# A change to a kernel

A Trainium2 kernel in raw Bass. Each change is traced through the code before it is run; then its result is given, and at the end why.

## The inputs

The reference program's inputs, by name, type and shape:

~~~text
r_user_rep: float32 [512, 512]
r_indices: int32 [512, 50]
L0_rec_item_embeddings: float32 [12500, 512]
L0_rec_W_fuse: float32 [1024, 512]
L0_rec_b_fuse: float32 [512]
L0_rec_W_proj: float32 [512, 12500]
L0_rec_b_proj: float32 [12500]
~~~

## The kernel

This version passes the check below.

~~~python
from contextlib import ExitStack
import concourse.bass as bass
from concourse import mybir
P = 128
F32 = mybir.dt.float32
F32R = mybir.dt.float32r
I32 = mybir.dt.int32
ALU = mybir.AluOpType
ACT = mybir.ActivationFunctionType
AX_X = mybir.AxisListType.X
ACC_SLOTS = 5
LAPS = 2
TURN = LAPS * ACC_SLOTS
MIN_TURNS = 2
CHUNK = 500
RESIDENT = 8
EARLY = 3
LATE = 6
AHEAD = 2
ROUND_F32 = float(2 ** 23)
def retrieval_scores(nc, user, indices, table, w_fuse, b_fuse, w_proj, b_proj, out):
    B, H = user.shape
    K = indices.shape[1]
    V = table.shape[0]
    TILES = B // P
    HK = H // P
    CHUNKS = V // CHUNK
    LAST = V - 1
    PAD = (K + 7) // 8 * 8
    PAIRS = RESIDENT // 2
    PHASE1 = TILES * RESIDENT
    assert B % P == 0 and H % P == 0 and V % CHUNK == 0 and K % TURN == 0 and TILES == 4 and HK == 4
    assert LATE == RESIDENT - 2 and RESIDENT % 2 == 0 and (CHUNKS - 1) % RESIDENT == 0 and CHUNKS > 2 * RESIDENT
    idx_dram = indices.rearrange("(t p) k -> p t k", p=P)
    user_dram = user.rearrange("(t p) h -> p t h", p=P)
    wf_dram = w_fuse.rearrange("(s k p) n -> s p k n", s=2, p=P)
    bf_dram = b_fuse.rearrange("(k p) -> p k", p=P)
    wp_dram = w_proj.rearrange("(k p) v -> k p v", p=P)
    bp_dram = b_proj.rearrange("(a v) -> a v", a=1)
    out_dram = out.rearrange("(t p) v -> t p v", p=P)
    with ExitStack() as ctx:
        def sb(name, shape, dt=F32):
            return ctx.enter_context(nc.sbuf_tensor(name, shape, dt))
        def sem(name):
            return ctx.enter_context(nc.semaphore(name))
        w_hi = sb("w_hi", [P, RESIDENT, HK, CHUNK], F32R)
        w_lo = sb("w_lo", [P, RESIDENT, HK, CHUNK], F32R)
        w_raw = sb("w_raw", [P, 2, HK, CHUNK])
        f_hi = sb("f_hi", [P, TILES, HK, P], F32R)
        f_lo = sb("f_lo", [P, TILES, HK, P], F32R)
        acc = sb("acc", [P, 2, ACC_SLOTS, H])
        early = sb("early", [P, 2, HK, 512])
        user_t = early[:, 0, :, 0:B]
        wf_user = early[:, 1, :, 0:H]
        bias = early[:, :, :, :].rearrange("p a k n -> p (a k) n")
        bias_rows = bias[0:RESIDENT, RESIDENT - 1, 0:CHUNK]
        user_sb = acc[:, 1, 0:TILES, :]
        wf_ret = sb("wf_ret", [P, HK, H])
        ret_t = sb("ret_t", [P, HK, P])
        last_row = sb("last_row", [P, H])
        bf_col = sb("bf_col", [P, HK])
        out_sb = sb("out_sb", [P, TILES, CHUNK])
        key = out_sb[:, 0, 0:TILES * K].rearrange("p (t k) -> p t k", k=K)
        flags = out_sb[:, 1, 0:TILES * K].rearrange("p (t k) -> p t k", k=K)
        key_left = out_sb[:, 2, 0:2 * K].rearrange("p (a k) -> p a k", k=K)
        ones_row = out_sb[0:1, 3, 0:P]
        ident = sb("ident", [P, P])
        idx = sb("idx", [P, TILES, K], I32)
        key_sorted = sb("key_sorted", [P, PAD])
        rows = sb("rows", [P, TILES, PAD], I32)
        lap_rows = sb("lap_rows", [P, LAPS, ACC_SLOTS], I32)
        n_inner = sb("n_inner", [P, TILES])
        turns_f = sb("turns_f", [1, TILES])
        turns_i = sb("turns_i", [1, TILES], I32)
        n_left = sb("n_left", [P, TILES])
        banks = [ctx.enter_context(nc.psum_tensor(f"bank{i}", [P, 512], F32)) for i in range(8)]
        fused_ps = banks[0:HK]
        tr_ps = banks[4]
        pair_ps = banks[5:7]
        small_ps = banks[7]
        phase2_ps = fused_ps
        idx_landed = sem("idx_landed")
        user_landed = sem("user_landed")
        wf_user_landed = sem("wf_user_landed")
        wf_ret_landed = sem("wf_ret_landed")
        last_landed = sem("last_landed")
        last_spread = sem("last_spread")
        last_ready = sem("last_ready")
        bf_landed = sem("bf_landed")
        w_landed = [[sem(f"w_landed{e}_{k}") for k in range(HK)] for e in range(2)]
        bias_rows_landed = sem("bias_rows_landed")
        bias_spread = sem("bias_spread")
        bias_ready = sem("bias_ready")
        bias_landed = sem("bias_landed")
        out_stored = [sem(f"out_stored{t}") for t in range(TILES)]
        gathered = [[sem(f"gathered{t}_{s}") for s in range(ACC_SLOTS)] for t in range(TILES)]
        lap_rows_set = [sem(f"lap_rows_set{t}") for t in range(TILES)]
        sum_landed = sem("sum_landed")
        gathers_issued = sem("gathers_issued")
        pool_const = sem("pool_const")
        ident_ready = sem("ident_ready")
        ones_ready = sem("ones_ready")
        dve_step = sem("dve_step")
        rows_ready = sem("rows_ready")
        counted = sem("counted")
        counts_moved = sem("counts_moved")
        turns_ready = sem("turns_ready")
        turns_spread = sem("turns_spread")
        user_turned = sem("user_turned")
        user_t_ready = sem("user_t_ready")
        user_fused = sem("user_fused")
        summed = sem("summed")
        ret_turned = sem("ret_turned")
        ret_ready = sem("ret_ready")
        fused = sem("fused")
        f_hi_ready = sem("f_hi_ready")
        f_ready = sem("f_ready")
        hi_ready = sem("hi_ready")
        lo_ready = sem("lo_ready")
        projected = sem("projected")
        evacuated = sem("evacuated")
        def out_slot(t, c):
            return c % TILES if t == 0 else 2 * (t % 2) + c % 2
        def stored_before(t, e):
            return sum(out_slot(u, c) == (e if t == TILES else out_slot(t, e)) for u in range(t) for c in range(RESIDENT))
        def phase2_all(engine, ahead, body):
            step = ahead // 2
            for base in range(PAIRS, CHUNKS // 2, PAIRS):
                for a, b, d in ((0, PAIRS - step, step), (PAIRS - step, PAIRS, step - PAIRS)):
                    inside = min(b, (CHUNKS - 1) // 2 - step - base)
                    if inside > a:
                        with engine.Fori(a, inside) as j:
                            for e in range(2):
                                body(base + j, e, j, j + d)
                    for j in range(max(a, inside), b):
                        for e in range(2):
                            body(base + j, e, j, j + d if 2 * (base + j) + e + ahead < CHUNKS else None)
            body(CHUNKS // 2, 0, 0, None)
        def bias_ps(c):
            return pair_ps[c] if c < 2 else small_ps
        block = ctx.enter_context(nc.Block())
        @block.sync
        def _(sp):
            def load_unit(pair, e, k, wait=True):
                if wait:
                    sp.wait_ge(lo_ready, pair * (2 * HK) + (e - 2) * HK + k + 1)
                sp.dma_start(w_raw[:, e, k, :], wp_dram[k, :, bass.ds((2 * pair + e) * CHUNK, CHUNK)])\
                  .then_inc(w_landed[e][k], 16)
            def load_bias(c, slot):
                sp.dma_start(bias[:, bass.ds(slot, 1), 0:CHUNK],
                             bp_dram[:, bass.ds(c * CHUNK, CHUNK)].unsqueeze(1).to_broadcast([P, 1, CHUNK]))\
                  .then_inc(bias_landed, 16)
            def store(t, c, group, slot):
                sp.wait_ge(evacuated, group + 1)
                sp.dma_start(out_dram[t, :, bass.ds(c * CHUNK, CHUNK)], out_sb[:, slot, :])\
                  .then_inc(out_stored[slot], 16)
            def after_gather(lap, s):
                sp.wait_ge(gathered[0][s], 16 * (lap + 1))
            def load_wf_ret(k):
                sp.dma_start(wf_ret[:, k, :], wf_dram[1, :, k, :]).then_inc(wf_ret_landed, 16)
            sp.dma_start(idx[:], idx_dram).then_inc(idx_landed, 16)
            sp.dma_start(last_row[0:1, :], table[LAST:V, :]).then_inc(last_landed, 16)
            for k in range(HK):
                after_gather(0, k + 1)
                load_unit(0, 0, k, wait=False)
            for k in range(HK):
                after_gather(2 + k // 2, 2 * (k % 2))
                load_wf_ret(k)
            for c in range(1, EARLY + 2):
                if c == 2:
                    sp.wait_ge(user_fused, HK)
                    sp.dma_start(bias_rows, b_proj[0:RESIDENT * CHUNK].rearrange("(c n) -> c n", n=CHUNK))\
                      .then_inc(bias_rows_landed, 16)
                for k in range(HK):
                    load_unit(c // 2, c % 2, k, wait=c >= 2)
            def load_chunk(c):
                for k in range(HK):
                    load_unit(c // 2, c % 2, k)
            for c in range(EARLY + 2, LATE):
                load_chunk(c)
            for c in range(LATE - TILES):
                store(0, c, c, out_slot(0, c))
            sp.wait_ge(gathers_issued, 2)
            for c in range(LATE, RESIDENT):
                load_chunk(c)
                store(0, c - TILES, c - TILES, out_slot(0, c))
            for c in range(RESIDENT - TILES, RESIDENT):
                store(0, c, c, out_slot(0, c))
            for t in range(1, TILES - 1):
                with sp.Fori(0, PAIRS) as j:
                    for e in range(2):
                        store(t, 2 * j + e, t * RESIDENT + 2 * j + e, out_slot(t, e))
            for c in range(RESIDENT, RESIDENT + 2):
                load_chunk(c)
            t = TILES - 1
            for j in range(RESIDENT):
                store(t, j, t * RESIDENT + j, out_slot(t, j))
                load_unit(PAIRS + 1, j // HK, j % HK)
                if j < 2 + AHEAD:
                    if j:
                        sp.wait_ge(bias_landed, 16 * j)
                    load_bias(RESIDENT + j, j)
            def phase2(pair, e, ring, ring_ahead):
                c = 2 * pair + e
                for t in range(TILES):
                    store(t, c, TILES * c + t, t)
                    if ring_ahead is not None:
                        load_unit(pair + 1 + AHEAD // 2, e, t)
                        if t == 0:
                            sp.wait_ge(bias_landed, 16 * (c + AHEAD + 2 - RESIDENT))
                            load_bias(c + AHEAD + 2, 2 * ring_ahead + e)
            phase2_all(sp, AHEAD + 2, phase2)
            for t in range(TILES):
                sp.wait_ge(out_stored[t], 16 * (CHUNKS - RESIDENT + stored_before(TILES, t)))
        @block.gpsimd
        def _(pool):
            nc.gpsimd.memset(ident[:], 0.0).then_inc(pool_const, 1)
            nc.gpsimd.memset(ones_row, 1.0).then_inc(ones_ready, 1)
            pool.wait_ge(pool_const, 1)
            nc.gpsimd.affine_select(out=ident[:], in_=ident[:], compare_op=ALU.not_equal, fill=1.0, base=0,
                                    pattern=[[-1, P]], channel_multiplier=1).then_inc(ident_ready, 1)
            def gather(t, s, column, **how):
                return nc.gpsimd.indirect_dma_start(
                    out=acc[:, t % 2, s, :], out_offset=None, in_=table,
                    in_offset=bass.IndirectOffsetOnAxis(ap=column, axis=0), **how)
            for t in range(TILES):
                pool.wait_ge(rows_ready, 1 if t == 0 else PAD // 8 + t)
                if t == 1:
                    pool.wait_ge(user_turned, HK)
                if t >= 2:
                    pool.wait_ge(ret_turned, t - 1)
                for s in range(ACC_SLOTS):
                    gather(t, s, rows[:, t, s:s + 1]).then_inc(gathered[t][s], 16)
                if t == 0:
                    pool.wait_ge(rows_ready, 2)
                for s in range(ACC_SLOTS):
                    pool.wait_ge(gathered[t][s], 16)
                    gather(t, s, rows[:, t, ACC_SLOTS + s:ACC_SLOTS + s + 1], compute_op=ALU.add)\
                        .then_inc(gathered[t][s], 16)
                if t == 0:
                    pool.wait_ge(turns_ready, 1)
                    pool.wait_ge(rows_ready, PAD // 8)
                turns = pool.value_load(turns_i[0:1, t:t + 1], min_val=MIN_TURNS, max_val=K // TURN)
                with pool.Fori(1, turns) as turn:
                    for lap in range(LAPS):
                        first = (turn * LAPS + lap) * ACC_SLOTS
                        nc.gpsimd.tensor_copy(lap_rows[:, lap, :], rows[:, t, bass.ds(first, ACC_SLOTS)])\
                          .then_inc(lap_rows_set[t], 1)
                        pool.wait_ge(lap_rows_set[t], turn * LAPS + (lap + 1 - LAPS))
                        for s in range(ACC_SLOTS):
                            pool.wait_ge(gathered[t][s], turn * (16 * LAPS) + 16 * lap)
                            pool.sem_inc(sum_landed, 1)
                            gather(t, s, lap_rows[:, lap, s:s + 1], compute_op=ALU.add).then_inc(gathered[t][s], 16)
                pool.sem_inc(gathers_issued, 1)
        @block.scalar
        def _(act):
            def split_hi(pair, e, slot, free=None, units=range(HK)):
                for k in units:
                    act.wait_ge(w_landed[e][k], pair * 16 + 16)
                    if free is not None and k == 0:
                        act.wait_ge(projected, free)
                    nc.scalar.copy(w_hi[:, bass.ds(slot, 1), k, :], w_raw[:, e, k:k + 1, :]).then_inc(hi_ready, 1)
            act.dma_start(user_sb, user_dram).then_inc(user_landed, 16)
            act.dma_start(wf_user, wf_dram[0]).then_inc(wf_user_landed, 16)
            with nc.allow_non_contiguous_dma(reason="512 words, once"):
                act.dma_start(bf_col[:], bf_dram).then_inc(bf_landed, 16)
            for k in range(HK):
                act.wait_ge(user_turned, k + 1)
                nc.scalar.copy(user_t[:, k, :], banks[k][:, :]).then_inc(user_t_ready, 1)
            def spread_bias(c):
                act.wait_ge(bias_spread, c + 1)
                nc.scalar.copy(bias[:, c, 0:CHUNK], bias_ps(c)[:, 0:CHUNK]).then_inc(bias_ready, 1)
            def mean(t):
                act.wait_ge(ret_turned, t + 1)
                if t:
                    act.wait_ge(fused, HK * t)
                nc.scalar.mul(ret_t[:], tr_ps[:, :].rearrange("p (k n) -> p k n", k=HK), 1.0 / K)\
                  .then_inc(ret_ready, 1)
            def fused_hi(t, k):
                act.wait_ge(fused, HK * t + k + 1)
                nc.scalar.activation(f_hi[:, t, k, :], fused_ps[k][:, t * P:(t + 1) * P], ACT.Identity,
                                     bias=bf_col[:, k:k + 1]).then_inc(f_hi_ready, 1)
            act.wait_ge(last_spread, 1)
            nc.scalar.copy(last_row[:], pair_ps[0][:, :]).then_inc(last_ready, 1)
            split_hi(0, 0, 0)
            mean(0)
            act.wait_ge(bf_landed, 16)
            for k in range(HK):
                split_hi(0, 1, 1, units=(k,))
                fused_hi(0, k)
            for c in range(2):
                spread_bias(c)
            for c in range(2, LATE + 1):
                if c == LATE:
                    mean(1)
                split_hi(c // 2, c % 2, c)
                spread_bias(c)
            for k in range(HK):
                split_hi(LATE // 2, 1, LATE + 1, units=(k,))
                fused_hi(1, k)
            spread_bias(LATE + 1)
            for t in range(2, TILES):
                mean(t)
                for k in range(HK):
                    fused_hi(t, k)
            with act.Fori(0, PAIRS) as j:
                for e in range(2):
                    split_hi(j + PAIRS, e, 2 * j + e, 2 * j + (TILES - 1) * RESIDENT + e + 1)
            with act.Fori(0, PAIRS) as j:
                for e in range(2):
                    split_hi(j + 2 * PAIRS, e, 2 * j + e, j * (2 * TILES) + PHASE1 + TILES * (e + 1))
            split_hi(CHUNKS // 2, 0, 0, PHASE1 + TILES * RESIDENT + TILES)
        @block.vector
        def _(dve):
            steps = [0]
            def then(instruction):
                steps[0] += 1
                instruction.then_inc(dve_step, 1)
                dve.wait_ge(dve_step, steps[0])
            def split_lo(e, slot, k, count):
                dve.wait_ge(hi_ready, count)
                nc.vector.tensor_tensor(w_lo[:, bass.ds(slot, 1), k, :], w_raw[:, e, k:k + 1, :],
                                        w_hi[:, bass.ds(slot, 1), k, :].bitcast(F32), ALU.subtract)\
                  .then_inc(lo_ready, 1)
            def sort(t):
                src = key[:, t, :]
                for n in range(PAD // 8):
                    top = key_sorted[:, 8 * n:8 * n + 8]
                    then(nc.vector.max(top, src))
                    if t == 0:
                        nc.vector.tensor_scalar(rows[:, t, 8 * n:8 * n + 8], top, -1.0, float(LAST),
                                                ALU.mult, ALU.add).then_inc(rows_ready, 1)
                    if n < PAD // 8 - 1:
                        rest = key_left[:, n % 2, :]
                        then(nc.vector.match_replace(out=rest, in_to_replace=top, in_values=src, imm_value=0.0))
                        src = rest
                if t:
                    nc.vector.tensor_scalar(rows[:, t, :], key_sorted[:], -1.0, float(LAST), ALU.mult, ALU.add)\
                      .then_inc(rows_ready, 1)
                dve.wait_ge(rows_ready, PAD // 8 + t)
            dve.wait_ge(idx_landed, 16)
            then(nc.vector.tensor_scalar(key, idx[:], 0.0, float(V), ALU.is_lt, ALU.mult))
            then(nc.vector.tensor_tensor(key, key, idx[:], ALU.add))
            then(nc.vector.tensor_scalar(key, key, 0.0, float(LAST), ALU.max, ALU.min))
            then(nc.vector.tensor_scalar(key, key, -1.0, float(LAST), ALU.mult, ALU.add))
            sort(0)
            then(nc.vector.tensor_scalar(flags, key, 0.0, None, ALU.is_gt))
            nc.vector.tensor_reduce(n_inner[:], flags, AX_X, ALU.add).then_inc(counted, 1)
            dve.wait_ge(counts_moved, 1)
            then(nc.vector.tensor_reduce(turns_f[:], small_ps[0:1, :].rearrange("a (t p) -> a t p", p=P), AX_X, ALU.max))
            then(nc.vector.tensor_scalar(turns_f[:], turns_f[:], float(TURN * MIN_TURNS), 1.0 / TURN,
                                         ALU.max, ALU.mult))
            then(nc.vector.tensor_scalar(turns_f[:], turns_f[:], 0.5 - 0.5 / TURN, ROUND_F32, ALU.add, ALU.add))
            then(nc.vector.tensor_scalar(turns_f[:], turns_f[:], ROUND_F32, None, ALU.subtract))
            nc.vector.tensor_copy(turns_i[:], turns_f[:]).then_inc(turns_ready, 1)
            dve.wait_ge(turns_spread, 1)
            then(nc.vector.tensor_scalar(n_left[:], small_ps[:, 0:TILES], -float(TURN), float(K),
                                         ALU.mult, ALU.add))
            def split_chunk(c):
                for k in range(HK):
                    split_lo(c % 2, c, k, HK * c + k + 1)
            for t in range(1, TILES):
                sort(t)
            split_chunk(0)
            def add_up(t, slots):
                if 0 in slots:
                    add_up.turns = dve.value_load(turns_i[0:1, t:t + 1], min_val=MIN_TURNS, max_val=K // TURN)
                    if t == 0:
                        dve.wait_ge(last_ready, 1)
                total = acc[:, t % 2, 0, :]
                for s in slots:
                    dve.wait_ge(gathered[t][s], add_up.turns * (16 * LAPS))
                    if s == 0:
                        then(nc.vector.scalar_tensor_tensor(total, last_row[:], n_left[:, t:t + 1], total,
                                                            ALU.mult, ALU.add))
                    elif s < ACC_SLOTS - 1:
                        then(nc.vector.tensor_tensor(total, total, acc[:, t % 2, s, :], ALU.add))
                    else:
                        nc.vector.tensor_tensor(total, total, acc[:, t % 2, s, :], ALU.add).then_inc(summed, 1)
            def fused_lo(t, k):
                dve.wait_ge(f_hi_ready, HK * t + k + 1)
                nc.vector.scalar_tensor_tensor(f_lo[:, t, k, :], fused_ps[k][:, t * P:(t + 1) * P],
                                               bf_col[:, k:k + 1], f_hi[:, t, k, :].bitcast(F32),
                                               ALU.add, ALU.subtract).then_inc(f_ready, 1)
            def evacuate(ps, group, slot, bias_slot, stored=None):
                dve.wait_ge(projected, group + 1)
                if stored is not None:
                    dve.wait_ge(out_stored[slot], stored)
                nc.vector.tensor_tensor(out_sb[:, slot:slot + 1, :], ps[:, 0:CHUNK].unsqueeze(1),
                                        bias[:, bass.ds(bias_slot, 1), 0:CHUNK], ALU.add).then_inc(evacuated, 1)
            def evacuate_first(c):
                dve.wait_ge(bias_ready, c + 1)
                evacuate(pair_ps[c % 2], c, out_slot(0, c), c, 16 * (c // TILES) if c >= TILES else None)
            def evacuate_pair(t, j, parts=(0, 1)):
                for e in parts:
                    evacuate(pair_ps[e], t * RESIDENT + 2 * j + e, out_slot(t, e), 2 * j + e,
                             16 * (stored_before(t, e) + j))
            add_up(0, range(ACC_SLOTS))
            dve.wait_ge(bf_landed, 16)
            for k in range(HK):
                split_lo(1, 1, k, HK + k + 1)
                fused_lo(0, k)
            split_chunk(2)
            for c in range(LATE - 1):
                evacuate_first(c)
                if c + EARLY < LATE:
                    split_chunk(c + EARLY)
            add_up(1, range(ACC_SLOTS - 1))
            evacuate_first(LATE - 1)
            add_up(1, range(ACC_SLOTS - 1, ACC_SLOTS))
            split_chunk(LATE)
            for k in range(HK):
                split_lo(1, LATE + 1, k, HK * (LATE + 1) + k + 1)
                fused_lo(1, k)
            for c in range(LATE, RESIDENT):
                evacuate_first(c)
            for t in range(1, TILES - 1):
                with dve.Fori(0, PAIRS - 2) as j:
                    evacuate_pair(t, j)
                add_up(t + 1, range(2))
                evacuate_pair(t, PAIRS - 2, (0,))
                add_up(t + 1, range(2, ACC_SLOTS))
                evacuate_pair(t, PAIRS - 2, (1,))
                evacuate_pair(t, PAIRS - 1, (0,))
                for k in range(HK):
                    fused_lo(t + 1, k)
                evacuate_pair(t, PAIRS - 1, (1,))
            for j in range(RESIDENT):
                evacuate_pair(TILES - 1, j // 2, (j % 2,))
                split_lo(j // HK, j // HK, j % HK, HK * RESIDENT + j + 1)
            def phase2(pair, e, ring, ring_ahead):
                c = 2 * pair + e
                dve.wait_ge(bias_landed, 16 * (c - RESIDENT + 1))
                for t in range(TILES):
                    evacuate(phase2_ps[t], TILES * c + t, t, 2 * ring + e,
                             16 * (c - RESIDENT + stored_before(TILES, t)))
                    if ring_ahead is not None:
                        split_lo(e, 2 * ring_ahead + e, t, HK * (c + AHEAD) + t + 1)
            phase2_all(dve, AHEAD, phase2)
        @block.tensor
        def _(pe):
            pe.wait_ge(ident_ready, 1)
            pe.wait_ge(user_landed, 16)
            for k in range(HK):
                for t in range(TILES):
                    m = nc.tensor.transpose(banks[k][:, t * P:(t + 1) * P], user_sb[:, t, k * P:(k + 1) * P], ident[:])
                m.then_inc(user_turned, 1)
            pe.wait_ge(counted, 1)
            for t in range(TILES):
                m = nc.tensor.matmul(small_ps[0:1, t * P:(t + 1) * P], n_inner[:, t:t + 1], ident[:],
                                     start=True, stop=True)
            m.then_inc(counts_moved, 1)
            pe.wait_ge(ones_ready, 1)
            pe.wait_ge(turns_ready, 1)
            nc.tensor.matmul(small_ps[:, 0:TILES], ones_row, turns_f[:], start=True, stop=True).then_inc(turns_spread, 1)
            pe.wait_ge(last_landed, 16)
            nc.tensor.matmul(pair_ps[0][:, :], ones_row, last_row[0:1, :], start=True, stop=True)\
              .then_inc(last_spread, 1)
            pe.wait_ge(user_t_ready, HK)
            pe.wait_ge(gathered[0][0], 16 * LAPS)
            pe.wait_ge(wf_user_landed, 16)
            for n in range(HK):
                for k in range(HK):
                    m = nc.tensor.matmul(fused_ps[n][:, :], wf_user[:, k, n * P:(n + 1) * P], user_t[:, k, :],
                                         start=(k == 0), stop=(k == HK - 1))
                m.then_inc(user_fused, 1)
            def spread_bias(c):
                if c == 0:
                    pe.wait_ge(bias_rows_landed, 16)
                if c > 2:
                    pe.wait_ge(bias_ready, c)
                nc.tensor.matmul(bias_ps(c)[:, 0:CHUNK], ident[0:RESIDENT, c:c + 1].to_broadcast([RESIDENT, P]),
                                 bias_rows, start=True, stop=True).then_inc(bias_spread, 1)
            def turn_sum(t):
                pe.wait_ge(summed, t + 1)
                if t:
                    pe.wait_ge(ret_ready, t)
                for k in range(HK):
                    m = nc.tensor.transpose(tr_ps[:, k * P:(k + 1) * P], acc[:, t % 2, 0, k * P:(k + 1) * P], ident[:])
                m.then_inc(ret_turned, 1)
            def fuse(t):
                pe.wait_ge(ret_ready, t + 1)
                if t == 0:
                    pe.wait_ge(wf_ret_landed, 16 * HK)
                for n in range(HK):
                    for k in range(HK):
                        m = nc.tensor.matmul(fused_ps[n][:, t * P:(t + 1) * P], wf_ret[:, k, n * P:(n + 1) * P],
                                             ret_t[:, k, :], start=False, stop=(k == HK - 1), skip_group_check=True)
                    m.then_inc(fused, 1)
            def project(t, slot, ps, free=None):
                if free is not None:
                    pe.wait_ge(evacuated, free)
                for k in range(HK):
                    hi, lo = w_hi[:, bass.ds(slot, 1), k, :], w_lo[:, bass.ds(slot, 1), k, :]
                    for f, w, first in ((f_hi, hi, k == 0), (f_hi, lo, False), (f_lo, hi, False)):
                        m = nc.tensor.matmul(ps[:, 0:CHUNK].unsqueeze(1), f[:, t, k, :], w, start=first,
                                             stop=(f is f_lo and k == HK - 1))
                m.then_inc(projected, 1)
            def project_pair(t, j, parts=(0, 1)):
                for e in parts:
                    first = t == 0 and type(j) is int and j == 0
                    project(t, 2 * j + e, pair_ps[e], None if first else t * RESIDENT + 2 * j + e - 1)
            turn_sum(0)
            fuse(0)
            for c in range(2):
                spread_bias(c)
            pe.wait_ge(f_ready, HK)
            for c in range(RESIDENT):
                if c == LATE:
                    turn_sum(1)
                    fuse(1)
                if 2 <= c + 1 < RESIDENT:
                    spread_bias(c + 1)
                if c < 2:
                    pe.wait_ge(bias_ready, c + 1)
                pe.wait_ge(lo_ready, HK * (c + 1))
                project_pair(0, c // 2, (c % 2,))
            for t in range(1, TILES):
                pe.wait_ge(f_ready, HK * (t + 1))
                with pe.Fori(0, PAIRS - 1) as j:
                    project_pair(t, j)
                if t == TILES - 1:
                    project_pair(t, PAIRS - 1)
                else:
                    turn_sum(t + 1)
                    project_pair(t, PAIRS - 1, (0,))
                    fuse(t + 1)
                    project_pair(t, PAIRS - 1, (1,))
            def phase2(c, slot):
                pe.wait_ge(lo_ready, HK * (c + 1))
                for t in range(TILES):
                    project(t, slot, phase2_ps[t], TILES * c + t - TILES + 1)
            for base in range(RESIDENT, CHUNKS - 1, RESIDENT):
                with pe.Fori(0, RESIDENT) as j:
                    phase2(base + j, j)
            phase2(CHUNKS - 1, 0)
_INS = ["r_user_rep", "r_indices", "L0_rec_item_embeddings", "L0_rec_W_fuse", "L0_rec_b_fuse", "L0_rec_W_proj",
        "L0_rec_b_proj"]
def kernel(**inputs):
    import numpy as np
    import concourse.bacc as bacc
    from concourse.bass_utils import run_bass_kernel_spmd
    nc = bacc.Bacc("TRN2", target_bir_lowering=False, num_devices=1, dynamic_dma_scratch_size=8192)
    arrays, args = {}, []
    for name in _INS:
        a = np.ascontiguousarray(inputs[name])
        arrays[name] = a
        args.append(nc.dram_tensor(name, a.shape, mybir.dt.from_np(a.dtype), kind="ExternalInput").ap())
    shape = (inputs["r_user_rep"].shape[0], inputs["L0_rec_W_proj"].shape[1])
    args.append(nc.dram_tensor("logits", shape, F32, kind="ExternalOutput").ap())
    retrieval_scores(nc, *args)
    r = run_bass_kernel_spmd(nc, [arrays], core_ids=[0])
    return r.results[0]["logits"]
~~~

## The check

Each version is built for the chip and then run in the instruction-level simulator with its race detector on. The run must end, and the outputs must be finite and agree with the reference within bounds. A version can fail by a data race, a semaphore race, a deadlock, NaN or inf, wrong values, a read of memory that it has not written, or a refusal by the build. The simulator fills memory that was never written with NaN and refuses most reads of bytes that still belong to an earlier tile.

## Change 1, to the kernel above

~~~diff
--- before.py
+++ after.py
@@ -30,7 +30,7 @@
     PAIRS = RESIDENT // 2
     PHASE1 = TILES * RESIDENT
     assert B % P == 0 and H % P == 0 and V % CHUNK == 0 and K % TURN == 0 and TILES == 4 and HK == 4
-    assert LATE == RESIDENT - 2 and RESIDENT % 2 == 0 and (CHUNKS - 1) % RESIDENT == 0 and CHUNKS > 2 * RESIDENT
+    assert LATE == RESIDENT - 2 == TILES + 2 and LATE - EARLY <= TILES and RESIDENT % 2 == 0 and (CHUNKS - 1) % RESIDENT == 0 and CHUNKS > 2 * RESIDENT
     idx_dram = indices.rearrange("(t p) k -> p t k", p=P)
     user_dram = user.rearrange("(t p) h -> p t h", p=P)
     wf_dram = w_fuse.rearrange("(s k p) n -> s p k n", s=2, p=P)
@@ -178,20 +178,22 @@
                     load_unit(c // 2, c % 2, k)
             for c in range(EARLY + 2, LATE):
                 load_chunk(c)
-            for c in range(LATE - TILES):
-                store(0, c, c, out_slot(0, c))
             sp.wait_ge(gathers_issued, 2)
             for c in range(LATE, RESIDENT):
+                store(0, c - LATE, c - LATE, out_slot(0, c - LATE))
                 load_chunk(c)
-                store(0, c - TILES, c - TILES, out_slot(0, c))
-            for c in range(RESIDENT - TILES, RESIDENT):
+            for c in range(RESIDENT - LATE, RESIDENT):
                 store(0, c, c, out_slot(0, c))
-            for t in range(1, TILES - 1):
-                with sp.Fori(0, PAIRS) as j:
+            def store_tile(t, a, b):
+                with sp.Fori(a, b) as j:
                     for e in range(2):
                         store(t, 2 * j + e, t * RESIDENT + 2 * j + e, out_slot(t, e))
+            store_tile(1, 0, PAIRS)
+            store_tile(2, 0, PAIRS - 2)
+            sp.wait_ge(gathers_issued, TILES)
             for c in range(RESIDENT, RESIDENT + 2):
                 load_chunk(c)
+            store_tile(2, PAIRS - 2, PAIRS)
             t = TILES - 1
             for j in range(RESIDENT):
                 store(t, j, t * RESIDENT + j, out_slot(t, j))
@@ -401,14 +403,14 @@
                 split_lo(1, 1, k, HK + k + 1)
                 fused_lo(0, k)
             split_chunk(2)
-            for c in range(LATE - 1):
+            for c in range(TILES):
                 evacuate_first(c)
                 if c + EARLY < LATE:
                     split_chunk(c + EARLY)
-            add_up(1, range(ACC_SLOTS - 1))
-            evacuate_first(LATE - 1)
-            add_up(1, range(ACC_SLOTS - 1, ACC_SLOTS))
+            add_up(1, range(ACC_SLOTS))
+            evacuate_first(TILES)
             split_chunk(LATE)
+            evacuate_first(TILES + 1)
             for k in range(HK):
                 split_lo(1, LATE + 1, k, HK * (LATE + 1) + k + 1)
                 fused_lo(1, k)
@@ -506,11 +508,11 @@
                 spread_bias(c)
             pe.wait_ge(f_ready, HK)
             for c in range(RESIDENT):
+                if 2 <= c + 1 < RESIDENT:
+                    spread_bias(c + 1)
                 if c == LATE:
                     turn_sum(1)
                     fuse(1)
-                if 2 <= c + 1 < RESIDENT:
-                    spread_bias(c + 1)
                 if c < 2:
                     pe.wait_ge(bias_ready, c + 1)
                 pe.wait_ge(lo_ready, HK * (c + 1))
~~~

### Trace

1. The diff, hunk by hunk.
   - Asserts: `LATE == TILES + 2` and `LATE - EARLY <= TILES` are added. These are constants only.
   - sync: the loop that stored chunks 0 and 1 before `gathers_issued` is removed. Chunks 0 and 1 are now stored ahead of the loads of chunks 6 and 7, and chunks 2 to 7 are stored after them. Tile 2's stores are split around a new wait `gathers_issued >= 4` and the loads of chunks 8 and 9. Touched: `out_sb` slots, `out_stored`, `w_raw`, `w_landed`.
   - vector: `evacuate_first(4)` moves behind the whole of `add_up(1)`, and `evacuate_first(5)` moves behind `split_chunk(6)`. Touched: `acc`, `summed`, `evacuated`, `lo_ready`.
   - tensor: `spread_bias(c + 1)` moves ahead of `turn_sum(1); fuse(1)` at c = 6. Touched: `small_ps`, `bias_spread`, `tr_ps`, `fused_ps`.

2. Asserts. LATE = 6, RESIDENT - 2 = 6 and TILES + 2 = 6. LATE - EARLY = 3, which is at most 4. All hold.

3. sync, phase 1. `load_unit` waits `lo_ready >= 4*(c-2)+k+1`, so chunk c needs the low split of chunk c-2. Chunk 5 needs `lo_ready` 16. Then comes `gathers_issued >= 2`. Next is `store(0, 0)` (evacuated 1), chunk 6 (lo_ready up to 20), `store(0, 1)` (evacuated 2) and chunk 7 (lo_ready up to 24). Stores of 2 to 7 follow, each waiting `evacuated >= c + 1`.
   Is each chunk stored once, and from the right slot? Chunks 0 and 1 come from the loop and 2 to 7 from `range(RESIDENT - LATE, RESIDENT)`, with slot c % 4. Yes.

4. vector against sync. The vector queue runs evacuate 0, split 3, evacuate 1, split 4, evacuate 2, split 5, evacuate 3. None of those evacuations waits on `out_stored`, because `c >= TILES` is false. `lo_ready` therefore reaches 24 without any store.
   `add_up(1, range(ACC_SLOTS))` waits on `gathered[1][s]`. Pool issues tile 1 after `rows_ready` and `user_turned`, which do not depend on a store. `evacuate_first(4)` needs `out_stored[0] >= 16`, from `store(0, 0)`, which only needs evacuated 1 and `gathers_issued` 2. `split_chunk(6)` needs chunk 6, which needs `lo_ready` 20, already passed. `evacuate_first(5)` needs `out_stored[1] >= 16`, and `store(0, 1)` stands behind the issue of chunk 6 only. No cycle exists between these two queues.

5. vector against tensor, pair banks. `project` for c = 5 waits `evacuated >= 4` (free = c - 1), met by evacuate 3, which precedes `add_up(1)`. `project` for c = 6 waits `evacuated >= 5`, which evacuate 4 gives. c = 7 waits for 6, which evacuate 5 gives before split 7. `project` 7 also needs `lo_ready` 32, produced by the next vector loop. That loop's `fused_lo(1, k)` needs `f_hi_ready` 5 to 8, hence `fused` 5 to 8 from `fuse(1)`, which sits before project 6. The vector side closes if the tensor queue can reach `fuse(1)`.

6. tensor, the moved `spread_bias`. The code is:
   `if c > 2: pe.wait_ge(bias_ready, c)`, followed by a matmul into `bias_ps(c)`, which is `small_ps` for c >= 2.
   Trips:
   - c = 1: `spread_bias(2)`, no wait on `bias_ready`.
   - c = 2: `spread_bias(3)` waits `bias_ready >= 3`.
   - c = 5: `spread_bias(6)` waits `bias_ready >= 6`.
   - c = 6: `spread_bias(7)` waits `bias_ready >= 7`, and now does so ahead of `turn_sum(1)`.
   - c = 7: `2 <= 8 < 8` is false, so nothing is issued.
   Question: who raises `bias_ready` to 7, and does that need `turn_sum(1)`?

7. scalar, untouched by the diff. `bias_ready` is incremented only by the copy in scalar's `spread_bias(c)`, once per call. Calls 0 and 1 give 2. The loop `for c in range(2, LATE + 1)` then gives 3 at c = 2, 4 at c = 3, 5 at c = 4 and 6 at c = 5. At c = 6 the body is:
   `if c == LATE: mean(1)`
   `split_hi(c // 2, c % 2, c)`
   `spread_bias(c)`
   The seventh increment is therefore behind `mean(1)` in scalar program order. `mean(1)` begins with `act.wait_ge(ret_turned, t + 1)`, that is `ret_turned >= 2`.

8. Source of `ret_turned` 2. The only increment is `m.then_inc(ret_turned, 1)` in the tensor engine's `turn_sum`. `turn_sum(0)` gives 1 and `turn_sum(1)` gives 2. `turn_sum(1)` is now issued after `spread_bias(7)` in the same tensor stream, and that stream is stopped at `bias_ready >= 7`.
   The ring is: tensor waits for `bias_ready` 7; scalar would give it after `mean(1)`; `mean(1)` waits for `ret_turned` 2; tensor would give that only after its present wait.

9. Test of an escape. Could the wait be passed by a matmul reorder? The Trainium skill says only LDWEIGHTS is pulled ahead in TensorE's queue, and matmuls stay in program order. `turn_sum(1)` also stands after an explicit `pe.wait_ge`, so it cannot overtake. Could `bias_ready` count differently? The calls before `mean(1)` are c = 0, 1, 2, 3, 4, 5, which makes six. Seven is out of reach. In the earlier order `turn_sum(1)` came first, giving `ret_turned` 2, then `fuse(1)` waited `ret_ready` 2 from `mean(1)` itself, after which scalar went on to split 6 and bias 6. That is the order the ring needs, and the hunk removes it.

10. Do the streams reach this point without an earlier fault? Tensor at c = 5 needs `lo_ready` 24, `bias_ready` 6 and `evacuated` 4, all available by steps 3 to 5 and 7. Bias order for the early chunks is unchanged, as are the `small_ps` hand-offs: each spread into that bank waits for scalar's copy of the preceding one. `evacuate_first(5)` needs `bias_ready >= 6`, which is met. The moved `add_up(1)` keeps its `then` chain and its gather waits, and `acc` parity 1 is read only after `gathered[1][s]` is full. No unordered access appears before the stall.

11. The later sync hunk. `store_tile(2, 0, 2)` covers groups 16 to 19 and `store_tile(2, 2, 4)` covers 20 to 23, each once. `gathers_issued >= 4` needs pool's tile 3, which waits `ret_turned >= 2`, a count that never comes here because of step 8. In itself this wait would be reachable: `turn_sum(2)` and the tile 3 gathers do not depend on chunk 8, and vector's evacuations of tile 2 need only stores that sync has already issued. This hunk adds no earlier fault.

12. Weighing. The ring of steps 6 to 8 does not depend on timing or data: tensor stops before `turn_sum(1)` on every schedule. Scalar stops in `mean(1)`. Vector goes on until it needs chunk 6's high part, and stops at `split_chunk(6)`, since `split_hi` for chunk 6 also follows `mean(1)`. Sync then stops on later loads or stores. Every operand stays legal and no new memory is used, so the build has nothing new to refuse by hardware rules. The forecast is a deadlock between the tensor and scalar queues in phase 1.

Verdict before the run: it deadlocks (chance of passing: 2 in 100).

### Result

The version deadlocked.

~~~text
DeadlockException: Deadlock detected!
simulate(): machine quiescent with 13 timeline(s) still parked — deadlock:
  Core 0: PE waits for ACT, ACT waits for PE.
  The program has branches, so an instruction said to be still to come may never run.
  Core 0: PE is stuck at I-2974 (Matmult, kernel.py:474): bias_ready (Sem118) is 6 and must be >= 7. ACT I-1563 (TensorCopy, kernel.py:274) would add 1, but comes 6 instructions after I-1552, where ACT is stuck; 1 more instruction would add to it.
  Core 0: ACT is stuck at I-1552 (EventSemaphore, just before kernel.py:279): ret_turned (Sem163) is 1 and must be >= 2. PE I-2980 (Matmult, kernel.py:481) would add 1, but comes 5 instructions after I-2974, where PE is stuck; 2 more instructions would add to it.
  Core 0: PL is stuck at I-1334 (RegisterMove, just before kernel.py:225): ret_turned (Sem163) is 1 and must be >= 2. PE I-2980 (Matmult, kernel.py:481) would add 1, but comes 5 instructions after I-2974, where PE is stuck; 2 more instructions would add to it.
  Core 0: DVE is stuck at I-2059 (
~~~

## Trying a fix

Steps 6 to 8 found this ring: PE stands in `spread_bias(7)` with `bias_ready` at 6 of 7, ACT in `mean(1)` with `ret_turned` at 1 of 2. Moving `mean(1)` behind ACT's `spread_bias(6)` supplies the seventh count and keeps the new tensor order.

~~~diff
--- before.py
+++ after.py
@@ -294,8 +294,7 @@
                 spread_bias(c)
             for c in range(2, LATE + 1):
-                if c == LATE:
-                    mean(1)
                 split_hi(c // 2, c % 2, c)
                 spread_bias(c)
+            mean(1)
             for k in range(HK):
                 split_hi(LATE // 2, 1, LATE + 1, units=(k,))
~~~

Scalar's seventh `bias_ready` now needs only chunk 6 and `bias_spread` 7, which tensor issues at c = 5. Chunk 6 needs `gathers_issued` 2, `evacuated` 1 and `lo_ready` 20, all free of `ret_turned` 2. Tensor then reaches `turn_sum(1)`, and `mean(1)` still precedes every `fused_hi(1, k)`. The counts stay the same. The remaining risk is a second fault in the sync or vector hunks, whose `out_stored` counts and split stores recount correctly. Chance of passing: 89 in 100.

The patched version passed the check.

The pass confirms that the ring is gone and, in simulation, that the sync and vector hunks hold beside it; no run tested either alone, and the patched version was not run on a chip. The patch cures the fault and keeps all of the change. It gives up an overlap: `mean(1)` and `turn_sum(1)` now stand behind chunk 6's load and high split. Restoring the old tensor order is the other place to mend (not run).

## Why change 1 failed

The rule that decides the case comes from the code: a queue cannot pass its own wait, so a cycle of such waits never ends. A chip would hang too (not run). The Trainium skill, in "Debugging Trainium Hangs", names unsatisfiable semaphore waits as a cause of hangs.

Before the change, `turn_sum(1)` and `fuse(1)` preceded `spread_bias(7)`, and that order let scalar finish `mean(1)` and go on to bias 6.

The trace in hindsight. The forecast was right, by the real cause; steps 6 to 8 decided it.

Step 11 is false at "vector's evacuations of tile 2 need only stores that sync has already issued". Group 22 (j = 3, e = 0) needs group 20's store, which lies in `store_tile(2, PAIRS - 2, PAIRS)`, after the new wait. No ring follows: of the tensor engine's counts tile 3's gathers wait only for `ret_turned` 2, and chunks 8 and 9 need `lo_ready` up to 32, from phase 1.

The patched version's pass settles in simulation that the sync and vector hunks bring no deadlock of their own beside the mended order.

To carry over. When a semaphore wait is moved ahead of other work in one engine's stream, count the increments its producer can make before that producer waits, directly or through other engines, on the work now placed behind it.
